# A change to a kernel

A Trainium2 kernel in raw Bass. Each change is traced through the code before it is run; then its result is given, and at the end why.

## The inputs

The reference program's inputs, by name, type and shape:

~~~text
x: float32 [16, 112, 256]
ctx_1024: float32 [16, 375, 256]
mask_Bx1xSxS2_if1: int32 [16, 1, 112, 375]
L0_attn_Wq: float32 [256, 256]
L0_attn_bq: float32 [256]
L0_attn_Wk: float32 [256, 256]
L0_attn_bk: float32 [256]
L0_attn_Wv: float32 [256, 256]
L0_attn_bv: float32 [256]
L0_attn_Wo: float32 [256, 256]
L0_xattn_Wq: float32 [256, 256]
L0_xattn_bq: float32 [256]
L0_xattn_Wk: float32 [256, 256]
L0_xattn_bk: float32 [256]
L0_xattn_Wv: float32 [256, 256]
L0_xattn_bv: float32 [256]
L0_xattn_Wo: float32 [256, 256]
L0_xattn_bo: float32 [256]
L0_ffn_gate_w: float32 [1024, 256]
L0_ffn_up_w: float32 [1024, 256]
L0_ffn_down_w: float32 [256, 1024]
L0_ffn_s_in: float32 [1]
L0_ffn_s_in_down: float32 [1]
~~~

## The kernel

This version passes the check below. Parts that the changes do not touch are left out, as marked.

~~~python
from contextlib import ExitStack
import concourse.bass as bass
from concourse import mybir
FP32, BF16, I32 = mybir.dt.float32, mybir.dt.bfloat16, mybir.dt.int32
RMAX = bass.bass_isa.ReduceOp.max
ALU, ACT, AX = mybir.AluOpType, mybir.ActivationFunctionType, mybir.AxisListType
B, TOK, D = 16, 112, 256
H, DH = 16, 16
KEYS = 375
NKC, KP = 3, 125
FF = 1024
P = 128
NE = D // P
HM = H // NE
NPAIR = H // 2
BLK = 16
NT = B * TOK // P
# ... lines 18 to 22 left out
FP4_MAX, FP8_MAX = 6.0, 448.0
FP4_SHIFT = 2.0 ** 22 * (1 + 2.0 ** -7)
FP8_SHIFT = 2.0 ** 20 * (1 + 2.0 ** -7)
FP8_TINY, FP8_STEP = 2.0 ** -6, 2.0 ** -9
# ... lines 27 to 39 left out
def wait(eng, sem, value):
    if isinstance(value, int) and value <= 0:
        return
    eng.wait_ge(sem, value)
def decoder_layer(nc, x, ctx_in, mask, a_wq, a_bq, a_wk, a_bk, a_wv, a_bv, a_wo,
                  c_wq, c_bq, c_wk, c_bk, c_wv, c_bv, c_wo, c_bo,
                  w_gate, w_up, w_down, s_in, s_in_down, out):
    with ExitStack() as stack:
        attention = ExitStack()
        def sb(name, shape, dt=FP32):
            return attention.enter_context(nc.sbuf_tensor(name, shape, dt))
# ... lines 51 to 98 left out
        rden, oT = sa("rden", [P, NE, TOK]), sa("oT", [P, NE, TOK])
# ... lines 100 to 103 left out
        w_sc, w_su, w_dq, w_inv = (sa("w_" + n, [P, WBK]) for n in ("sc", "su", "dq", "inv"))
# ... lines 105 to 109 left out
        y_ps = my_ps[0:TOK, D:2 * D]
        v_ps = xv_ps[0:TOK, D:2 * D]
        s = {n: sem("a_" + n) for n in (
            "zeroed", "made", "aux", "rows", "link_d", "link_p", "stats", "rstd", "shift", "w_ps", "w_sb", "bv_cols", "bv_ps",
            "bv_row", "xn", "biased", "xnT_ps", "xnT", "qk_ps", "qz", "v_ps", "v", "s1_ps", "max", "mT_ps", "mT", "s2_ps",
            "exp", "pv", "oT", "y_ps", "y_read", "w_max", "w_gmax", "w_inv", "w_t", "w_mag", "w_r", "w_q")}
# ... lines 116 to 129 left out
        with nc.Block() as block:
# ... lines 131 to 158 left out
            def _(pool):
                pool.memset(identf[:], 0.0).then_inc(s["link_p"], 1)
                pool.memset(identb[:], 0.0).then_inc(s["link_p"], 1)
                pool.memset(own2[:], SCALE).then_inc(s["link_p"], 1)
                pool.wait_ge(s["link_p"], 3)
# ... lines 164 to 211 left out
                for t in range(B + LAG + 1):
                    if t < B:
                        pool.wait_ge(s["xn"], t + 1)
                        pool.tensor_tensor(xs[:, t, :], xs[:, t, :], bv_row[:], ALU.add).then_inc(s["biased"], 1)
# ... lines 216 to 219 left out
                    if 0 <= i < WN and not second:
                        pool.wait_ge(s["w_inv"], i + 1)
                        pool.tensor_tensor(in_blocks(w_t[:]), in_blocks(weight_part(raw_w, 0, i)), over_blocks(w_inv[:]),
                                           ALU.mult).then_inc(s["w_t"], 1)
                    if 0 <= i < WN and second:
                        pool.wait_ge(s["w_r"], i + 1)
                        pool.tensor_tensor(in_blocks(weight_part(q_w, 0, i)), in_blocks(w_r[:]),
                                           over_blocks(w_sc8[:, i % 2]), ALU.mult).then_inc(s["w_q"], 1)
            @block.vector
            def _(dve):
                link = Links(dve, s["link_d"])
# ... lines 231 to 238 left out
                def statistics(g):
# ... lines 240 to 246 left out
                    dve.tensor_scalar(varp[:, g * XG:(g + 1) * XG], mv[:, g * XG:(g + 1) * XG, 1], EPS, None, ALU.add
                                      ).then_inc(s["stats"], 1)
                def shift(g):
                    dve.wait_ge(s["rstd"], g + 1)
                    part = mv[:, g * XG:(g + 1) * XG, 0]
                    dve.scalar_tensor_tensor(out=part, in0=part, scalar=-1.0, in1=rstd[:, g * XG:(g + 1) * XG, 0],
                                             op0=ALU.mult, op1=ALU.mult).then_inc(s["shift"], 1)
# ... lines 254 to 257 left out
                for n in range(2):
                    dve.tensor_scalar(bq_own[:, n], abq[:], own2[:, n:n + 1], None, ALU.mult)
                dve.tensor_scalar(bv_cols[:], abv[:].unsqueeze(2).to_broadcast([P, NE, TOK]), 1.0, None, ALU.mult
                                  ).then_inc(s["bv_cols"], 1)
                def row_max(b, u):
                    dve.wait_ge(s["s1_ps"], b + 1)
                    wait(dve, s["mT_ps"], b)
                    dve.tensor_reduce(mpad[:].rearrange("p g (j r) -> p j g r", r=32)[:, 2 * u:2 * u + 2, :, 2],
                                      s_ps[0:TOK, 2 * u:2 * u + 2, 0:4 * TOK].rearrange("p j (g k) -> p j g k", g=4),
                                      AX.X, ALU.max, negate=True).then_inc(s["max"], 1)
                def outputs(b):
                    dve.wait_ge(s["pv"], b + 1)
                    wait(dve, s["y_ps"], b)
                    link(dve.reciprocal(rden[:].rearrange("p c q -> p (c q)"), ho_ps[:, NE * TOK:2 * NE * TOK]))
                    dve.tensor_tensor(oT[:].rearrange("p c q -> p (c q)"), ho_ps[:, 0:NE * TOK],
                                      rden[:].rearrange("p c q -> p (c q)"), ALU.mult).then_inc(s["oT"], 1)
                def residual(b):
                    dve.wait_ge(s["y_ps"], b + 1)
                    dve.wait_ge(s["biased"], b + 1)
                    dve.tensor_tensor(xs[:, b, :], y_ps, xs[:, b, :], ALU.add).then_inc(s["y_read"], 1)
# ... lines 278 to 280 left out
                def global_scales():
                    dve.wait_ge(s["w_gmax"], 1)
                    dve.wait_ge(ld_g, 32)
                    link(dve.reciprocal(glob[:], gmax[:]))
                    link(dve.tensor_scalar(glob[:], glob[:], FP8_MAX * FP4_MAX, None, ALU.mult))
                    dve.tensor_scalar(g6w[:], glob[:], 1.0 / FP4_MAX, None, ALU.mult)
                    dve.tensor_scalar(rgw[:], glob[:], 1.0 + 2.0 ** -22, None, ALU.mult)
                    dve.tensor_scalar(alpha[:, 2:3], glob[:, 2:3], gs[:, 1:2], None, ALU.mult)
                    link(dve.tensor_scalar(alpha[:, 0:2], glob[:, 0:2], gs[:, 0:1], None, ALU.mult))
                    dve.reciprocal(alpha[:], alpha[:])
                    link(dve.reciprocal(rgw[:], rgw[:]))
                def weight_scales(i):
                    n = i // 2
                    half = slice(i % 2 * WBK, (i % 2 + 1) * WBK)
                    link(dve.tensor_scalar(w_sc[:], w_amax[:, n, half], g6w[:, n:n + 1], FP8_MAX, ALU.mult, ALU.min))
                    link(dve.tensor_scalar(w_sm[:], w_sc[:], FP8_TINY, FP8_SHIFT, ALU.max, ALU.mult))
                    link(dve.tensor_tensor(w_su[:], w_sc[:], w_sm[:], ALU.add))
                    wait(dve, s["w_q"], i - 1)
                    link(dve.tensor_tensor(w_sc8[:, i % 2], w_su[:], w_sm[:], ALU.subtract))
                    link(dve.tensor_scalar(w_dq[:], w_sc8[:, i % 2], FP8_STEP, rgw[:, n:n + 1], ALU.max, ALU.mult))
                    wait(dve, s["w_t"], i)
                    dve.reciprocal(w_inv[:], w_dq[:]).then_inc(s["w_inv"], 1)
                def weight_rounded(i):
                    dve.wait_ge(s["w_mag"], i + 1)
                    link(dve.scalar_tensor_tensor(out=w_t[:], in0=w_mag[:], scalar=FP4_SHIFT, in1=w_t[:],
                                                  op0=ALU.max, op1=ALU.add))
                    wait(dve, s["w_q"], i)
                    link(dve.scalar_tensor_tensor(out=w_r[:], in0=w_mag[:], scalar=FP4_SHIFT, in1=w_t[:],
                                                  op0=ALU.max, op1=ALU.subtract))
                    dve.tensor_scalar(w_r[:], w_r[:], FP4_MAX, -FP4_MAX, ALU.min, ALU.max).then_inc(s["w_r"], 1)
                def weights(t):
                    if 2 <= t < 5:
                        dve.wait_ge(ld_f, 48)
                        link(dve.tensor_reduce(w_amax[:, t - 2], in_blocks(raw_w[:, t - 2]), AX.X, ALU.max,
                                               apply_absolute_value=True))
                        if t == 4:
                            dve.tensor_reduce(wmax[:], w_amax[:], AX.X, ALU.max).then_inc(s["w_max"], 1)
# ... lines 318 to 337 left out
            def _(act):
# ... lines 339 to 345 left out
                def normal(b):
                    act.wait_ge(s["shift"], b // XG + 1)
                    wait(act, s["xnT_ps"], b - 1)
                    act.activation(xn[:, b % 2], xs[:, b, :], ACT.Identity, bias=mv[:, b, 0:1],
                                   scale=rstd[:, b, 0:1]).then_inc(s["xn"], 1)
# ... lines 351 to 357 left out
                for t in range(B + LAG + 1):
# ... lines 359 to 369 left out
                    if 0 <= b < B:
# ... lines 371 to 374 left out
                        wait(act, s["pv"], b)
# ... lines 376 to 378 left out
                    if t < B:
                        act.wait_ge(s["qk_ps"], t + 1)
                        wait(act, s["s2_ps"], t - 2)
                        for m in range(NE):
                            act.activation(kT[:, t % 3, m], qk_ps[:, (NE + m) * TOK:(NE + m + 1) * TOK], ACT.Identity,
                                           bias=abk[:, m:m + 1])
                        for g in range(4):
                            m, n = g // 2, g % 2
                            last = act.activation(qz[:, t % 3, g], qk_ps[:, m * TOK:(m + 1) * TOK], ACT.Identity,
                                                  bias=bq_own[:, n, m:m + 1], scale=own2[:, n:n + 1])
                        last.then_inc(s["qz"], 1)
                        if t == 0:
                            act.wait_ge(s["bv_ps"], 1)
                            act.copy(bv_row[:], y_ps).then_inc(s["bv_row"], 1)
                        act.wait_ge(s["v_ps"], t + 1)
                        wait(act, s["pv"], t - 3)
# ... lines 395 to 398 left out
                    if 0 <= i < WN and not second:
                        act.wait_ge(s["w_t"], i + 1)
                        act.activation(w_mag[:], w_t[:], ACT.Abs, scale=FP4_SHIFT).then_inc(s["w_mag"], 1)
            @block.tensor
            def _(pe):
# ... lines 404 to 439 left out
                def head_outputs(b):
                    pe.wait_ge(s["exp"], 2 * b + 2)
                    pe.wait_ge(s["v"], b + 1)
                    wait(pe, s["oT"], b)
# ... lines 444 to 455 left out
                    last.then_inc(s["pv"], 1)
# ... lines 457 to 480 left out
                def project(b):
                    pe.wait_ge(s["oT"], b + 1)
                    wait(pe, s["mT"], min(b + 2, B))
                    for c in range(NE):
                        last = pe.matmul(y_ps, oT[:, c], woT[:, c, :], start=(c == 0), stop=(c == NE - 1))
                    last.then_inc(s["y_ps"], 1)
# ... lines 487 to 490 left out
                for t in range(B + LAG + 1):
# ... lines 492 to 516 left out
                    if t == 0:
                        pe.wait_ge(s["w_sb"], 4)
                        pe.wait_ge(s["bv_cols"], 1)
                        for c in range(NE):
                            last = pe.matmul(y_ps, bv_cols[:, c], woT[:, c, :], start=(c == 0), stop=(c == NE - 1))
                        last.then_inc(s["bv_ps"], 1)
        one.close()
        def deviations(var_sem, pow_sem, shift_sem):
            with nc.Block() as block:
                @block.vector
                def _(dve):
                    dve.tensor_scalar(varp[:], mv[:, :, 1], EPS, None, ALU.add).then_inc(var_sem, 1)
                    dve.wait_ge(pow_sem, 1)
                    dve.scalar_tensor_tensor(out=mv[:, :, 0], in0=mv[:, :, 0], scalar=-1.0, in1=rstd[:, :, 0],
                                             op0=ALU.mult, op1=ALU.mult).then_inc(shift_sem, 1)
# ... lines 532 to 536 left out
        NPT = NT // 2
        HC = 2 * FF
        HBK, XBK = HC // BLK, 2 * D // BLK
# ... lines 540 to 547 left out
        oT = sb("oT", [P, 2, NE, TOK])
# ... lines 549 to 556 left out
        x_stat, x_mv = sb("x_stat", [P, NT, 6]), sb("x_mv", [P, NT, 2])
        x_varp, x_rstd, x_shift_t, x_half = (sb(n, [P, NT]) for n in ("x_varp", "x_rstd", "x_sh", "x_half"))
        g6, rg = sb("g6", [P, 2]), sb("rg", [P, 2])
        g6_x = sb("g6_x", [P, XBK])
        rg_x = sb("rg_x", [P, XBK])
        x_unit, x_t = sb("x_unit", [P, 2 * D]), sb("x_t", [P, 2 * D])
        x_mag, x_r = sb("x_mag", [P, 2 * D], BF16), sb("x_r", [P, 2 * D], BF16)
        x_amax, x_sc, x_su, x_dq, x_inv = (sb("x_" + n, [P, XBK]) for n in ("amax", "sc", "su", "dq", "inv"))
        x_sm, x_sc8 = sb("x_sm", [P, XBK], BF16), sb("x_sc8", [P, XBK], BF16)
        qx = sb("qx", [P, NT, D], BF16)
        gateT, upT = sb("gateT", [P, NE, FF], BF16), sb("upT", [P, NE, FF], BF16)
        downT = sb("downT", [P, FF // P, D], BF16)
        unit = sb("unit", [P, 2, HC])
        unit_t = work[:, 0:HC]
        mag = work[:, HC:HC + HC // 2].bitcast(BF16)
        r16 = work[:, HC + HC // 2:2 * HC].bitcast(BF16)
        qv = sb("qv", [P, 2, HC], BF16)
        silu = sb("silu", [P, 2, FF])
# ... lines 575 to 582 stand in the diff
        wide = attention.enter_context(nc.psum_tensor("wide", [P, 2, 512], FP32))
        gate_ps, up_ps = scores[:, 0:2], scores[:, 2:4]
        xT_ps = wide[:, 0].bitcast(BF16)[:, 0:2 * D].rearrange("p (a c t) -> p a c t", a=2, c=NE)
        hT_ps = wide[:, 1].bitcast(BF16).rearrange("p (c t) -> p c t", c=FF // P)
        y_ps = small[:].rearrange("p (a d) -> p a d", a=2)
# ... lines 588 to 594 stand in the diff
            dst = (gateT, upT, downT)[i // 2][:].rearrange("p a b -> p (a b)")
            return dst[:, i % 2 * FF:(i % 2 + 1) * FF]
        def pair_output(h):
            c, j = h // 2 // 4, h // 2 % 4
            return head_out[32 * j:32 * j + 32, c * TOK:(c + 1) * TOK]
        def pair_values(rows, r, kc, h):
            return v[0:rows, r, kc, h // 2, h % 2:h % 2 + 2, :].rearrange("p s d -> p (s d)")
        def blocks(ap):
            return ap.rearrange("p (n s) -> p n s", s=BLK)
        def spread(ap, n):
            return ap.unsqueeze(2).to_broadcast([P, n, BLK])
        def pieces():
            for b in range(B):
                row = 0
                while row < TOK:
                    tile, off = (b * TOK + row) // P, (b * TOK + row) % P
                    n = min(TOK - row, P - off)
                    yield b, row, tile, off, n
                    row += n
        def last_batch(p):
            return (2 * P * (p + 1) - 1) // TOK
        def pair_begun(n):
# ... lines 617 to 629 stand in the diff
        x_in = [sem(f"x_in{p}") for p in range(NPT)]
        stored = [sem(f"stored{r}") for r in range(2)]
        with nc.Block() as block:
            @block.sync
            def _(sp):
                for n in range(B + 2):
                    if n + 1 >= 2 and n + 1 < B:
                        wait(sp, s["ctxT_ps"], n)
                        load_context(sp, n + 1, (n + 1) % 2)
                        wait(sp, s["pen"], n)
                        load_mask(sp, n + 1, (n + 1) % 2)
                    if n >= 2:
                        sp.wait_ge(s["x2"], n - 1)
# ... lines 643 to 656 left out
            def _(dve):
                link = Links(dve, s["link_d"])
# ... lines 659 to 661 left out
                def value_bias():
                    rest = cbv
                    for n in range(3):
                        link(dve.tensor_copy(bv_part[:], rest[:]))
                        last = dve.tensor_copy(bv_parts[32 * n:32 * n + 1, :], bv_part[32 * n:32 * n + 1, :])
                        if n < 2:
                            link(dve.tensor_tensor(bv_rest[:], rest[:], bv_part[:], ALU.subtract))
# ... lines 669 to 671 left out
                dve.tensor_scalar(g6[:], gs[:], 1.0 / FP4_MAX, None, ALU.mult)
                link(dve.tensor_scalar(rg[:], gs[:], 1.0 + 2.0 ** -22, None, ALU.mult))
                link(dve.reciprocal(rg[:], rg[:]))
                dve.tensor_scalar(g6_x[:], g6[:, 0:1].to_broadcast([P, XBK]), 1.0, None, ALU.mult)
                dve.tensor_scalar(rg_x[:], rg[:, 0:1].to_broadcast([P, XBK]), 1.0, None, ALU.mult).then_inc(s["consts"], 1)
                def weight_piece(i):
                    dve.wait_ge(s["wT_ps"], i + 1)
                    dve.tensor_copy(weight_half(i), wT_ps(i)).then_inc(s["w_sb"], 1)
                def key_max(q, kc):
                    b, r, _ = q
                    wait(dve, s["s_ps"], 3 * b + kc + 1)
                    dve.tensor_reduce(negmax[0:KP, :],
                                      scores[0:KP, :, 0:4 * TOK].rearrange("p j (h t) -> p t j h", h=4),
                                      AX.XY, ALU.max, negate=True).then_inc(s["max"], 1)
                def head_sum(q, kc, u):
# ... lines 687 to 689 left out
                    link(dve.tensor_reduce(den[0:KP, kc, half], ex2[0:KP, kc, :, half, :].rearrange("p g t s -> p t g s"),
                                           AX.XY, ALU.add))
                def inverse(q, kc):
                    b, r, _ = q
                    dve.reciprocal(rden[0:KP, kc, :], den[0:KP, kc, :]).then_inc(s["rden"], 1)
                def penalty(q):
# ... lines 696 to 698 left out
                    dve.tensor_scalar(pen[:, r], mask_sb[:, r].rearrange("t u (p c) -> t u c p", c=NKC), 0, PEN,
                                      ALU.is_equal, ALU.mult).then_inc(s["pen"], 1)
                def residual(q):
                    b, r, _ = q
                    wait(dve, s["y_ps"], b + 1)
                    wait(dve, s["biased"], b + 1)
                    dve.tensor_tensor(xs[:, b, :], small[0:TOK, 0:D], xs[:, b, :], ALU.add).then_inc(s["x2"], 1)
# ... lines 706 to 710 left out
                def x_variance(p):
                    for t in (2 * p, 2 * p + 1):
                        last = dve.bn_aggr(x_mv[:, t, :], x_stat[:, t, :])
                    link(last)
                    dve.tensor_scalar(x_varp[:, 2 * p:2 * p + 2], x_mv[:, 2 * p:2 * p + 2, 1], EPS, None, ALU.add
                                      ).then_inc(s["x_var"], 1)
                def x_shift(p):
                    dve.wait_ge(s["x_rstd"], p + 1)
                    dve.scalar_tensor_tensor(out=x_shift_t[:, 2 * p:2 * p + 2], in0=x_mv[:, 2 * p:2 * p + 2, 0], scalar=-1.0,
                                             in1=x_rstd[:, 2 * p:2 * p + 2], op0=ALU.mult, op1=ALU.mult
                                             ).then_inc(s["x_shift"], 1)
                def x_block_max(p):
                    dve.wait_ge(s["x_norm"], 2 * p + 2)
                    dve.tensor_reduce(x_amax[:], blocks(x_unit[:]), AX.X, ALU.max,
                                      apply_absolute_value=True).then_inc(s["x_amax"], 1)
                def x_inverse(p):
                    dve.wait_ge(s["x_dq"], p + 1)
                    wait(dve, s["x_t"], p)
                    dve.reciprocal(x_inv[:], x_dq[:]).then_inc(s["x_inv"], 1)
                def x_shifted(p):
                    dve.wait_ge(s["x_mag"], p + 1)
                    dve.scalar_tensor_tensor(out=x_t[:], in0=x_mag[:], scalar=FP4_SHIFT, in1=x_t[:],
                                             op0=ALU.max, op1=ALU.add).then_inc(s["x_sum"], 1)
                def x_rounded(p):
                    dve.wait_ge(s["x_sum"], p + 1)
                    wait(dve, s["x_q"], p)
                    link(dve.scalar_tensor_tensor(out=x_r[:], in0=x_mag[:], scalar=FP4_SHIFT, in1=x_t[:],
                                                  op0=ALU.max, op1=ALU.subtract))
                    dve.tensor_scalar(x_r[:], x_r[:], FP4_MAX, -FP4_MAX, ALU.min, ALU.max).then_inc(s["x_r"], 1)
                def scales(p):
                    if p == 0:
                        dve.wait_ge(s["wide_read"], 3 * B)
# ... lines 743 to 758 stand in the diff
                    dve.wait_ge(s["up_ps"], n)
                    wait(dve, s["t"], 2 * p - 2)
                    dve.scalar_tensor_tensor(
                        out=unit[:, p % 2, a * FF:(a + 1) * FF].rearrange("p (c f) -> p c f", c=2), in0=up_ps,
                        scalar=alpha[:, 1:2], in1=silu[:, a].rearrange("p (c f) -> p c f", c=2),
                        op0=ALU.mult, op1=ALU.mult).then_inc(s["hidden"], 1)
                def rounded(p):
                    for a in range(2):
                        c = slice(a * FF, (a + 1) * FF)
                        dve.wait_ge(s["mag"], 2 * p + a + 1)
                        last = dve.scalar_tensor_tensor(out=unit_t[:, c], in0=mag[:, c], scalar=FP4_SHIFT,
                                                        in1=unit_t[:, c], op0=ALU.max, op1=ALU.add)
                    link(last)
                    wait(dve, s["qh"], 2 * p)
                    link(dve.scalar_tensor_tensor(out=r16, in0=mag, scalar=FP4_SHIFT, in1=unit_t,
                                                  op0=ALU.max, op1=ALU.subtract))
                    dve.tensor_scalar(r16, r16, FP4_MAX, -FP4_MAX, ALU.min, ALU.max).then_inc(s["clipped"], 1)
                def rounded_last():
                    p = NPT - 1
                    parts = [(slice(a * FF, (a + 1) * FF), slice(a * HBK // 2, (a + 1) * HBK // 2)) for a in range(2)]
                    dve.wait_ge(s["inv"], p + 1)
                    for c, bs in parts:
                        dve.tensor_tensor(blocks(unit_t[:, c]), blocks(unit[:, p % 2, c]), spread(inv[:, bs], HBK // 2),
                                          ALU.mult).then_inc(s["t"], 1)
                    for a, (c, bs) in enumerate(parts):
                        dve.wait_ge(s["mag"], 2 * p + a + 1)
                        dve.wait_ge(s["qh"], 2 * p)
                        link(dve.scalar_tensor_tensor(out=unit_t[:, c], in0=mag[:, c], scalar=FP4_SHIFT,
                                                      in1=unit_t[:, c], op0=ALU.max, op1=ALU.add))
                        link(dve.scalar_tensor_tensor(out=r16[:, c], in0=mag[:, c], scalar=FP4_SHIFT, in1=unit_t[:, c],
# ... lines 789 to 795 stand in the diff
                    dve.wait_ge(s["d_ps"], p + a + 1)
                    dve.wait_ge(stored[p % 2], 16 * (p // 2))
                    dve.scalar_tensor_tensor(out=ores[:, p % 2, a], in0=y_last[a], scalar=alpha[:, 2:3],
                                             in1=xt[:, 2 * p + a, :], op0=ALU.mult, op1=ALU.add).then_inc(s["out"], 1)
                def output(p):
                    dve.wait_ge(s["d_ps"], p + 1)
                    wait(dve, stored[p % 2], 16 * (p // 2))
                    dve.scalar_tensor_tensor(out=ores[:, p % 2], in0=y_ps, scalar=alpha[:, 2:3],
                                             in1=xt[:, 2 * p:2 * p + 2, :], op0=ALU.mult, op1=ALU.add
                                             ).then_inc(s["out"], 1)
                for n in range(-1, B):
                    new, now, old, older = (in_turn(n + i) for i in (1, 0, -1, -2))
                    first, second, third, fourth = (pair_begun(n - i) for i in range(4))
# ... lines 809 to 816 left out
                    if second is not None:
                        x_shift(second)
# ... lines 819 to 829 left out
                    if second is not None:
                        x_block_max(second)
                    if third is not None:
                        x_inverse(third)
                    if fourth is not None:
                        x_shifted(fourth)
# ... lines 836 to 848 left out
                    if fourth is not None:
                        x_rounded(fourth)
                    if now:
                        head_sum(now, 1, 1)
                        inverse(now, 1)
                final = in_turn(B - 1)
                head_sum(final, 2, 0)
                head_sum(final, 2, 1)
                inverse(final, 2)
                hidden(0, 0)
                residual(in_turn(B - 2))
                hidden(0, 1)
                for k in range(1, NPT + 1):
                    scales(k - 1)
                    if k < NPT:
                        hidden(k, 0)
# ... lines 865 to 891 stand in the diff
                        x_statistics(NPT - 1)
                        x_variance(NPT - 1)
                rounded_last()
                output(NPT - 2)
                output_last(0)
                output_last(1)
            @block.scalar
            def _(act):
                def half_exp(q, kc, i):
                    b, r, _ = q
                    wait(act, s["sm_ps"], 6 * b + 2 * kc + i + 1)
                    wait(act, s["pv"], 3 * b + kc - 2)
# ... lines 904 to 906 left out
                def normal(b):
                    wait(act, s["xnT_ps"], b - 1)
                    act.activation(xn[:, b % 2], xs[:, b, :], ACT.Identity, bias=mv[:, b, 0:1],
                                   scale=rstd[:, b, 0:1]).then_inc(s["xn"], 1)
# ... lines 911 to 920 left out
                def values(q):
                    b, r, _ = q
                    wait(act, s["v_ps"], b + 1)
                    wait(act, s["pv"], 3 * b - 3)
# ... lines 925 to 927 left out
                def queries(q):
# ... lines 929 to 931 left out
                    for m in range(NE):
                        last = act.activation(qT[:, r, m], small[:, m * TOK:(m + 1) * TOK],
                                              ACT.Identity, bias=cbq[:, m:m + 1])
                    last.then_inc(s["small_read"], 1)
                def output_copy(q):
                    b, r, _ = q
                    wait(act, s["pv"], 3 * b + 3)
                    wait(act, s["y_ps"], b - 1)
                    act.copy(oT[:, r].rearrange("p g t -> p (g t)"), head_out[:, 0:NE * TOK]).then_inc(s["oT"], 1)
                def keys(q, m):
                    b, r, _ = q
                    wait(act, s["k_ps"], 2 * b + m + 1)
                    wait(act, s["s_ps"], 3 * b - 3)
                    last = act.activation(kT[:, r, m], wide[:, m, 0:KEYS], ACT.Identity, bias=cbk[:, m:m + 1])
                    if m == NE - 1:
                        last.then_inc(s["wide_read"], 1)
                def x_normal(p):
                    act.wait_ge(s["x_shift"], p + 1)
                    wait(act, s["x_t"], p)
                    for a in range(2):
# ... lines 952 to 957 stand in the diff
                    act.activation(x_mag[:], x_t[:], ACT.Abs, scale=FP4_SHIFT).then_inc(s["x_mag"], 1)
                def input_T_copy(p):
                    act.wait_ge(s["xT_ps"], p + 1)
                    wait(act, s["up_ps"], 2 * p)
                    act.copy(xT[:], xT_ps).then_inc(s["xT"], 1)
                def gated(p, a):
                    n = 2 * p + a
                    act.wait_ge(s["gate_ps"], n + 1)
                    wait(act, s["hidden"], n - 1)
                    act.activation(silu[:, a].rearrange("p (c f) -> p c f", c=2), gate_ps, ACT.Silu,
                                   scale=alpha[:, 0:1]).then_inc(s["silu"], 1)
                def magnitude(p, a):
                    c = slice(a * FF, (a + 1) * FF)
                    act.wait_ge(s["t"], 2 * p + a + 1)
                    act.activation(mag[:, c], unit_t[:, c], ACT.Abs, scale=FP4_SHIFT).then_inc(s["mag"], 1)
# ... lines 973 to 977 left out
                for n in range(-1, B):
# ... lines 979 to 984 left out
                    if second is not None:
                        x_normal(second)
# ... lines 987 to 992 left out
                    if third is not None:
                        x_magnitude(third)
                    if n == B - 1:
                        input_T_copy(0)
                    if new:
                        queries(new)
                    if old:
                        output_copy(old)
                    if new:
                        keys(new, 0)
                        keys(new, 1)
                    if now:
                        half_exp(now, 2, 0)
                        half_exp(now, 2, 1)
                    if n + 2 < B:
                        normal(n + 2)
# ... lines 1009 to 1014 stand in the diff
                    if k >= 2:
                        hidden_T_copy(k - 2, 0)
                    if k == 1:
# ... lines 1018 to 1025 stand in the diff
                        magnitude(k - 1, 0)
# ... lines 1027 to 1037 stand in the diff
                def normalise(q, kc):
                    b, r, _ = q
                    wait(pool, s["rden"], 3 * b + kc + 1)
                    over = rden[0:KP, kc, :].unsqueeze(1).unsqueeze(3).to_broadcast([KP, NPAIR, TOK, 2])
                    pool.tensor_tensor(ex2[0:KP, kc], ex2[0:KP, kc], over, ALU.mult).then_inc(s["prob"], 1)
                def own_queries(q):
                    b, r, _ = q
                    wait(pool, s["s_ps"], 3 * b - 3)
                    wait(pool, s["small_read"], 2 * b + 2)
                    pool.tensor_tensor(qz[:, r], qT[:, r].unsqueeze(2).to_broadcast([P, NE, 2, TOK]),
                                       own2[:].unsqueeze(1).unsqueeze(3).to_broadcast([P, NE, 2, TOK]),
                                       ALU.mult).then_inc(s["qz"], 1)
                def output_bias(q):
                    b, r, _ = q
                    pool.wait_ge(s["xn"], b + 1)
                    pool.tensor_tensor(xs[:, b, :], xs[:, b, :], cbo[:], ALU.add).then_inc(s["biased"], 1)
                def x_deviation(p):
                    pool.wait_ge(s["x_var"], p + 1)
                    c = slice(2 * p, 2 * p + 2)
                    pool.tensor_tensor(x_rstd[:, c], x_varp[:, c], x_half[:, c], ALU.pow).then_inc(s["x_rstd"], 1)
                def x_scales(p):
                    pool.wait_ge(s["x_amax"], p + 1)
                    wait(pool, s["x_inv"], p)
                    link(pool.tensor_tensor(x_sc[:], x_amax[:], g6_x[:], ALU.mult))
                    link(pool.tensor_scalar(x_sc[:], x_sc[:], FP8_MAX, None, ALU.min))
                    link(pool.tensor_scalar(x_sm[:], x_sc[:], FP8_TINY, FP8_SHIFT, ALU.max, ALU.mult))
                    link(pool.tensor_tensor(x_su[:], x_sc[:], x_sm[:], ALU.add))
                    wait(pool, s["x_q"], p)
                    link(pool.tensor_tensor(x_sc8[:], x_su[:], x_sm[:], ALU.subtract))
# ... lines 1067 to 1079 stand in the diff
                    if p == 0:
                        pool.wait_ge(s["pv"], 3 * B)
                    for a in range(2):
                        c, bs = slice(a * FF, (a + 1) * FF), slice(a * HBK // 2, (a + 1) * HBK // 2)
                        pool.tensor_tensor(blocks(unit_t[:, c]), blocks(unit[:, p % 2, c]), spread(inv[:, bs], HBK // 2),
                                           ALU.mult).then_inc(s["t"], 1)
                def product(p):
                    pool.wait_ge(s["clipped"], p + 1)
# ... lines 1088 to 1094 stand in the diff
                    new, now, old = in_turn(n + 1), in_turn(n), in_turn(n - 1)
                    begun, earlier, earliest = pair_begun(n - 1), pair_begun(n - 2), pair_begun(n - 4)
                    if begun is not None:
                        x_deviation(begun)
                    if earliest is not None:
                        x_product(earliest)
                    if earlier is not None:
                        x_scales(earlier)
                    if old:
                        normalise(old, 2)
                    if earlier is not None:
                        x_units(earlier)
                    if now:
                        normalise(now, 0)
                    if new:
                        own_queries(new)
                        output_bias(new)
                    if now:
                        normalise(now, 1)
                x_deviation(NPT - 2)
                normalise(in_turn(B - 1), 2)
                for k in range(1, NPT + 1):
                    if k == 2:
# ... lines 1118 to 1137 stand in the diff
                def small_free():
                    wait(pe, s["small_read"], acts.value())
                    wait(pe, s["x2"], projects.value())
                    wait(pe, s["w_sb"], pieces_read.value())
                def wide_free():
                    wait(pe, s["wide_read"], wide_uses.value())
                    wide_uses.n += 1
                def penalties(q, kc, i):
                    b, r, _ = q
                    wait(pe, s["exp"], 6 * b + 2 * kc - 1 + i)
                    for u in range(2):
                        for n in range(2):
                            bank = scores[0:KP, 2 * i + n, 0:4 * TOK].rearrange("p (a t) -> p a t", t=TOK)
                            pe.matmul(bank[:, :, u * HALF:(u + 1) * HALF], pen[64 * n:64 * n + HALF, r, u, kc, :],
# ... lines 1152 to 1173 left out
                def head_outputs(q, kc, chunk):
                    b, r, _ = q
                    if chunk == 0:
                        wait(pe, s["prob"], 3 * b + kc + 1)
                        wait(pe, s["wide_read"], values_read(b))
                        if kc == 0:
                            wait(pe, s["oT"], b)
# ... lines 1181 to 1188 left out
                    if chunk == NE - 1:
                        last.then_inc(s["pv"], 1)
# ... lines 1191 to 1207 left out
                def weight_T(i):
# ... lines 1209 to 1214 left out
                    for j in range(FF // P):
# ... lines 1216 to 1220 left out
                        last = pe.transpose(wT_ps(i)[:, j * P:(j + 1) * P], src, identb[:])
                    last.then_inc(s["wT_ps"], 1)
# ... lines 1223 to 1248 left out
                def project(q):
                    b, r, _ = q
                    wait(pe, s["oT"], b + 1)
                    small_free()
                    projects.n += 1
                    for c in range(NE):
                        last = pe.matmul(small[0:TOK, 0:D], oT[:, r, c, :], cwo[:, c, :],
                                         start=(c == 0), stop=(c == NE - 1))
                    last.then_inc(s["y_ps"], 1)
                def x_T(p):
                    pe.wait_ge(s["x_q"], p + 1)
# ... lines 1260 to 1288 left out
                def hidden_T(p, a):
                    n = 2 * p + a
                    pe.wait_ge(s["qh"], n + 1)
                    wait(pe, s["hT"], n)
                    for c in range(FF // P):
                        last = pe.transpose(hT_ps[:, c, :], qv[:, p % 2, a * FF + c * P:a * FF + (c + 1) * P], identb[:])
                    last.then_inc(s["hT_ps"], 1)
                def down(p, a):
# ... lines 1297 to 1301 left out
                    for c in range(FF // P):
                        last = pe.matmul(y_last[a] if p == NPT - 1 else y_ps[:, a, :], hT[:, a, c, :], downT[:, c, :],
# ... lines 1304 to 1420 left out
~~~

## The check

Each version is built for the chip and then run in the instruction-level simulator with its race detector on. The run must end, and the outputs must be finite and agree with the reference within bounds. A version can fail by a data race, a semaphore race, a deadlock, NaN or inf, wrong values, a read of memory that it has not written, or a refusal by the build. The simulator fills memory that was never written with NaN and refuses most reads of bytes that still belong to an earlier tile. The race detector takes semaphore waits and drains, with what follows from them, as order. Queue order serves between TensorE's matmuls and transposes, except in the row-tile case below; on another engine it does not order a compute instruction's write after an earlier compute instruction's read, whatever the distance. It also counts as data races, when nothing orders them, two engines on one PSUM bank and 32-partition quadrant, reads included; two matmuls from different row tiles of one tiling mode into one bank and quadrant; and two Pool instructions in which different Q7 cores both read or both write the same 16 partitions, the cores being counted from each operand's start partition. A wait on an engine's compute instruction covers its earlier compute instructions. Most reads of SBUF or PSUM bytes last written under another tensor's name are refused, padding included.

## Change 1, to the kernel above

~~~diff
--- before.py
+++ after.py
@@ -575,8 +575,9 @@
         xT = sb("xT", [P, 2, NE, P], BF16)
         hT = sb("hT", [P, 2, FF // P, P], BF16)
         ores = sb("ores", [P, 2, 2, D])
-        inv = sb("b_inv", [P, HBK])
-        sm, sc8 = sb("b_sm", [P, HBK], BF16), sb("b_sc8", [P, 2, HBK], BF16)
+        inv = sb("b_inv", [P, HBK + XBK])
+        sm, sc8 = sb("b_sm", [P, HBK + XBK], BF16), sb("b_sc8", [P, 3, HBK + XBK], BF16)
+        x_minus = sb("x_minus", [P, 2])
         scores = attention.enter_context(nc.psum_tensor("scores", [P, 4, 512], FP32))
         head_out = attention.enter_context(nc.psum_tensor("head_out", [P, 512], FP32))
         small = attention.enter_context(nc.psum_tensor("small", [P, 512], FP32))
@@ -588,7 +589,7 @@
         y_last = (small[:, 0:D], head_out[:, 0:D])
         def scale_parts(p):
             bank = wide[:, 1] if p == 0 else head_out
-            return (bank[:, n * HBK:(n + 1) * HBK] for n in range(4))
+            return (bank[:, n * (HBK + XBK):(n + 1) * (HBK + XBK)] for n in (0, 1, 2, 0))
         def wT_ps(i):
             return (scores[:, 0], head_out[:], head_out[:], small[:], small[:], small[:])[i].bitcast(BF16)
         def weight_half(i):
@@ -617,13 +618,13 @@
             return next((p for p in range(NPT - 1) if last_batch(p) + 2 == n), None)
         def in_turn(b):
             return (b, b % 2, b // 2) if 0 <= b < B else None
-        WT = 6
+        joined = {0: NPT - 2, 2: NPT - 1}
         def values_read(b):
             return 3 * b + 3
         s = {n: sem("c_" + n) for n in (
             "xn", "biased", "pen", "xnT_ps", "small_read", "q_ps", "qz",
             "ctxT_ps", "wide_read", "k_ps", "v_ps", "s_ps", "max", "sm_ps", "exp", "rden", "prob",
-            "pv", "oT", "y_ps", "x2", "wT_ps", "link_d", "link_p",
+            "pv", "oT", "y_ps", "x2", "wT_ps", "link_d", "link_p", "link_a",
             "bv_parts", "w_sb", "consts", "x_var", "x_rstd", "x_shift", "x_norm", "x_amax", "x_dq", "x_inv", "x_t", "x_mag", "x_sum", "x_r", "x_q",
             "xT_ps", "xT", "gate_ps", "up_ps", "silu", "hidden", "inv", "t", "mag", "clipped", "qh",
             "hT_ps", "hT", "d_ps", "out")}
@@ -743,16 +744,27 @@
                     if p == 1:
                         dve.wait_ge(s["oT"], B)
                     b_amax, b_sc, b_su, b_dq = scale_parts(p)
+                    n = HBK
+                    if p in joined:
+                        n = HBK + XBK
+                        dve.wait_ge(s["x_norm"], 2 * joined[p] + 2)
+                        dve.tensor_reduce(b_amax[:, HBK:n], blocks(x_unit[:]), AX.X, ALU.max, apply_absolute_value=True)
                     dve.wait_ge(s["hidden"], 2 * p + 2)
-                    link(dve.tensor_reduce(b_amax, blocks(unit[:, p % 2]), AX.X, ALU.max, apply_absolute_value=True))
-                    link(dve.tensor_scalar(b_sc, b_amax, g6[:, 1:2], FP8_MAX, ALU.mult, ALU.min))
-                    link(dve.tensor_scalar(sm[:], b_sc, FP8_TINY, FP8_SHIFT, ALU.max, ALU.mult))
-                    link(dve.tensor_tensor(b_su, b_sc, sm[:], ALU.add))
-                    wait(dve, s["qh"], 2 * p - 2)
-                    link(dve.tensor_tensor(sc8[:, p % 2], b_su, sm[:], ALU.subtract))
-                    link(dve.tensor_scalar(b_dq, sc8[:, p % 2], FP8_STEP, rg[:, 1:2], ALU.max, ALU.mult))
+                    link(dve.tensor_reduce(b_amax[:, 0:HBK], blocks(unit[:, p % 2]), AX.X, ALU.max, apply_absolute_value=True))
+                    if p in joined:
+                        dve.tensor_scalar(b_sc[:, HBK:n], b_amax[:, HBK:n], g6[:, 0:1], FP8_MAX, ALU.mult, ALU.min)
+                    link(dve.tensor_scalar(b_sc[:, 0:HBK], b_amax[:, 0:HBK], g6[:, 1:2], FP8_MAX, ALU.mult, ALU.min))
+                    link(dve.tensor_scalar(sm[:, 0:n], b_sc[:, 0:n], FP8_TINY, FP8_SHIFT, ALU.max, ALU.mult))
+                    link(dve.tensor_tensor(b_su[:, 0:n], b_sc[:, 0:n], sm[:, 0:n], ALU.add))
+                    wait(dve, s["qh"], 2 * p - 4)
+                    link(dve.tensor_tensor(sc8[:, p % 3, 0:n], b_su[:, 0:n], sm[:, 0:n], ALU.subtract))
+                    if p in joined:
+                        dve.tensor_scalar(b_dq[:, HBK:n], sc8[:, p % 3, HBK:n], FP8_STEP, rg[:, 0:1], ALU.max, ALU.mult)
+                    link(dve.tensor_scalar(b_dq[:, 0:HBK], sc8[:, p % 3, 0:HBK], FP8_STEP, rg[:, 1:2], ALU.max, ALU.mult))
                     wait(dve, s["t"], 2 * p)
-                    dve.reciprocal(inv[:], b_dq).then_inc(s["inv"], 1)
+                    if p in joined:
+                        dve.wait_ge(s["x_t"], joined[p])
+                    dve.reciprocal(inv[:, 0:n], b_dq[:, 0:n]).then_inc(s["inv"], 1)
                 def hidden(p, a):
                     n = 2 * p + a + 1
                     dve.wait_ge(s["silu"], n)
@@ -789,7 +801,7 @@
                                                       op0=ALU.max, op1=ALU.subtract))
                         link(dve.tensor_scalar(r16[:, c], r16[:, c], FP4_MAX, -FP4_MAX, ALU.min, ALU.max))
                         dve.wait_ge(s["hT_ps"], 2 * p - 2)
-                        dve.tensor_tensor(blocks(qv[:, p % 2, c]), blocks(r16[:, c]), spread(sc8[:, p % 2, bs], HBK // 2),
+                        dve.tensor_tensor(blocks(qv[:, p % 2, c]), blocks(r16[:, c]), spread(sc8[:, p % 3, bs], HBK // 2),
                                           ALU.mult).then_inc(s["qh"], 1)
                 def output_last(a):
                     p = NPT - 1
@@ -865,27 +877,12 @@
                     if k >= 3:
                         output(k - 3)
                     if k == 1:
-                        x_shift(NPT - 2)
-                        x_shifted(NPT - 3)
-                        x_rounded(NPT - 3)
                         residual(final)
-                    if k == 2:
-                        x_inverse(NPT - 2)
-                        x_shift(NPT - 1)
-                    if k == 3:
-                        x_shifted(NPT - 2)
-                        x_rounded(NPT - 2)
-                    if k == 4:
-                        x_inverse(NPT - 1)
-                    if k == 5:
-                        x_shifted(NPT - 1)
-                        x_rounded(NPT - 1)
                     if k < NPT:
                         hidden(k, 1)
-                    if k == 1:
-                        x_block_max(NPT - 2)
-                    if k == 3:
-                        x_block_max(NPT - 1)
+                    if k in (1, 2, 4):
+                        x_shifted(NPT - 3 + k // 2)
+                        x_rounded(NPT - 3 + k // 2)
                     if k < NPT:
                         rounded(k - 1)
                     if k == 1:
@@ -952,6 +949,14 @@
                         t = 2 * p + a
                         act.activation(x_unit[:, a * D:(a + 1) * D], xt[:, t, :], ACT.Identity,
                                        bias=x_shift_t[:, t:t + 1], scale=x_rstd[:, t:t + 1]).then_inc(s["x_norm"], 1)
+                def x_shift_of(p):
+                    act.wait_ge(s["x_rstd"], p + 1)
+                    act.activation(x_minus[:], x_rstd[:, 2 * p:2 * p + 2], ACT.Identity, scale=-1.0).then_inc(s["link_a"], 1)
+                    act.wait_ge(s["link_a"], p - (NPT - 2) + 1)
+                    for a in range(2):
+                        t = 2 * p + a
+                        last = act.activation(x_shift_t[:, t:t + 1], x_mv[:, t, 0:1], ACT.Identity, scale=x_minus[:, a:a + 1])
+                    last.then_inc(s["x_shift"], 1)
                 def x_magnitude(p):
                     act.wait_ge(s["x_t"], p + 1)
                     wait(act, s["x_r"], p)
@@ -1009,6 +1014,8 @@
                 gated(0, 0)
                 gated(0, 1)
                 input_T_copy(1)
+                x_shift_of(NPT - 2)
+                x_normal(NPT - 2)
                 for k in range(1, NPT + 2):
                     if k < NPT:
                         gated(k, 0)
@@ -1018,8 +1025,11 @@
                         output_copy(in_turn(B - 1))
                     if k < NPT:
                         gated(k, 1)
-                    if k == 1:
-                        x_normal(NPT - 2)
+                    if k == 2:
+                        x_shift_of(NPT - 1)
+                        x_normal(NPT - 1)
+                    if k in (2, 4):
+                        x_magnitude(NPT - 3 + k // 2)
                     if k >= 2:
                         hidden_T_copy(k - 2, 1)
                     if k - 1 < NPT:
@@ -1027,11 +1037,6 @@
                         magnitude(k - 1, 1)
                     if 1 <= k < NPT - 1:
                         input_T_copy(k + 1)
-                    if k == 2:
-                        x_magnitude(NPT - 2)
-                        x_normal(NPT - 1)
-                    if k == 4:
-                        x_magnitude(NPT - 1)
             @block.gpsimd
             def _(pool):
                 link = Links(pool, s["link_p"])
@@ -1067,13 +1072,19 @@
                     link(pool.tensor_scalar(x_dq[:], x_sc8[:], FP8_STEP, None, ALU.max))
                     pool.tensor_tensor(x_dq[:], x_dq[:], rg_x[:], ALU.mult).then_inc(s["x_dq"], 1)
                 def x_units(p):
-                    pool.wait_ge(s["x_inv"], p + 1)
+                    over = x_inv[:]
+                    if p < NPT - 2:
+                        pool.wait_ge(s["x_inv"], p + 1)
+                    else:
+                        pool.wait_ge(s["inv"], 2 * (p - (NPT - 2)) + 1)
+                        over = inv[:, HBK:HBK + XBK]
                     wait(pool, s["x_r"], p)
-                    pool.tensor_tensor(blocks(x_t[:]), blocks(x_unit[:]), spread(x_inv[:], XBK), ALU.mult).then_inc(s["x_t"], 1)
+                    pool.tensor_tensor(blocks(x_t[:]), blocks(x_unit[:]), spread(over, XBK), ALU.mult).then_inc(s["x_t"], 1)
                 def x_product(p):
+                    by = x_sc8[:] if p < NPT - 2 else sc8[:, 2 * (p - (NPT - 2)), HBK:HBK + XBK]
                     pool.wait_ge(s["x_r"], p + 1)
                     pool.tensor_tensor(blocks(qx[:, 2 * p:2 * p + 2, :].rearrange("p a d -> p (a d)")), blocks(x_r[:]),
-                                       spread(x_sc8[:], XBK), ALU.mult).then_inc(s["x_q"], 1)
+                                       spread(by, XBK), ALU.mult).then_inc(s["x_q"], 1)
                 def units(p):
                     pool.wait_ge(s["inv"], p + 1)
                     wait(pool, s["clipped"], p)
@@ -1088,7 +1099,7 @@
                     wait(pool, s["hT_ps"], 2 * p - 2)
                     for a in range(2):
                         c, bs = slice(a * FF, (a + 1) * FF), slice(a * HBK // 2, (a + 1) * HBK // 2)
-                        pool.tensor_tensor(blocks(qv[:, p % 2, c]), blocks(r16[:, c]), spread(sc8[:, p % 2, bs], HBK // 2),
+                        pool.tensor_tensor(blocks(qv[:, p % 2, c]), blocks(r16[:, c]), spread(sc8[:, p % 3, bs], HBK // 2),
                                            ALU.mult).then_inc(s["qh"], 1)
                 pool.wait_ge(s["consts"], 1)
                 for n in range(-1, B):
@@ -1118,20 +1129,12 @@
                         x_deviation(NPT - 1)
                     if k >= 2:
                         product(k - 2)
+                    if k in (2, 3, 5):
+                        x_product(NPT - 3 + k // 2)
+                    if k in (2, 4):
+                        x_units(NPT - 3 + k // 2)
                     if k < NPT:
                         units(k - 1)
-                    if k == 1:
-                        x_product(NPT - 3)
-                        x_scales(NPT - 2)
-                    if k == 2:
-                        x_units(NPT - 2)
-                    if k == 3:
-                        x_product(NPT - 2)
-                        x_scales(NPT - 1)
-                    if k == 4:
-                        x_units(NPT - 1)
-                    if k == 5:
-                        x_product(NPT - 1)
             @block.tensor
             def _(pe):
                 acts, projects, wide_uses, pieces_read = Count(), Count(), Count(), Count()
~~~

### Trace

1. Hunks in order.
- `inv`, `sm`, `sc8` widen to HBK + XBK columns. `sc8` gets three slots. `x_minus` [P, 2] is new.
- `scale_parts` uses a pitch of HBK + XBK in bank `wide[:, 1]` or `head_out`, and its fourth part reuses offset 0.
- `WT` goes. `joined = {0: NPT - 2, 2: NPT - 1}` and semaphore `link_a` are new.
- DVE `scales(p)` takes over the x block scales of the joined pairs.
- `rounded_last` and Pool's `product` index `sc8` with `p % 3`.
- The DVE tail loop drops its `x_shift`, `x_inverse` and `x_block_max` calls and moves `x_shifted` and `x_rounded`.
- Act gains `x_shift_of` and moves `x_normal` and `x_magnitude`.
- Pool's `x_units` and `x_product` choose other operands for late pairs. The Pool tail loop has new trip conditions.

2. Constants: D = 256 and FF = 1024, so HC = 2048, HBK = 128, XBK = 32, NT = 14, NPT = 7. Thus `joined` is {0: 5, 2: 6}. The PSUM parts start at columns 0, 160, 320 and 0, and the last ends at 480 of 512 fp32, inside one bank. SBUF growth is 128 B for `inv`, 64 for `sm`, 448 for `sc8` and 8 for `x_minus`, about 650 B per partition. The total cannot be formed from the printed lines.

3. Does `b_dq` at the place of `b_amax` destroy live data? `b_amax` is last read by the two `b_sc` instructions. The second is inside `link`, and a wait on a compute instruction covers earlier compute instructions of that engine. The `sm`, `b_su` and `sc8` links follow before `b_dq` is written. The alias is closed by `link(dve.tensor_scalar(b_sc[:, 0:HBK], ...))`.

4. `x_shift_of(5)` on Act: are its inputs ready? It waits `x_rstd` >= 6, which Pool raises after `x_var`, which DVE raises after the linked `bn_aggr`, so `x_mv` is ordered too. `x_minus` is written, then `act.wait_ge(s["link_a"], 1)` passes before it is read. The second call waits for 2. The second write of `x_minus` follows `x_normal(5)`'s wait `x_shift` >= 6, which covers the earlier reads. Those waits also order the DVE increments of `x_shift` (1 to 5) before Act's sixth, since Act's `x_normal(4)` waited for 5. No race appears here.

5. Which pair does each engine reach in the loop `n` from -1 to 15? `last_batch` gives 2, 4, 6, 9, 11, 13, 15. Hence `pair_begun` returns 0 at 4, 1 at 6, 2 at 8, 3 at 11, 4 at 13 and 5 at 15.
- Pool: `earlier` is `pair_begun(n - 2)`, so `x_scales(4)` and `x_units(4)` run at n = 15. `earliest` is `pair_begun(n - 4)`, so `x_product(3)` runs at n = 15, and pair 4 would need n = 17.
- DVE: `fourth` is defined as `pair_begun(n - 3)`, so pair 4 would need n = 16, and `x_shifted(4)` is left to the tail.

After the loops `x_t` stands at 5 increments (pairs 0 to 4), `x_q` at 4 (pairs 0 to 3), and `x_r` at 4. Pair 4's product is still owed by the Pool tail.

6. DVE tail: `if k in (1, 2, 4)` with `NPT - 3 + k // 2` gives 4 + 0 = 4, 4 + 1 = 5 and 4 + 2 = 6. Those are the three owed pairs. Act tail: `k in (2, 4)` gives `x_magnitude(5)` and `x_magnitude(6)`, which agrees.

7. Pool tail: does the same expression serve `if k in (2, 3, 5): x_product(NPT - 3 + k // 2)`? At k = 2 it is 4 + 1 = 5, at k = 3 it is 4 + 1 = 5, and at k = 5 it is 4 + 2 = 6. Pair 5 is named twice and pair 4 never. The removed block had `x_product(NPT - 3)` at k = 1, and no other printed Pool line calls it.

8. What does Pool do at k = 2? It passes `x_deviation(6)` and `product(0)`, then enters `x_product(5)`, which executes `pool.wait_ge(s["x_r"], p + 1)`, so `x_r` >= 6. The only increment of `x_r` is the last instruction of `x_rounded`. DVE's k = 1 call `x_rounded(4)` waits `x_sum` >= 5 and `x_q` >= 4, both obtainable, and brings `x_r` to 5. The sixth comes from `x_rounded(5)` at DVE k = 2.

9. Can `x_rounded(5)` run? Before it, `x_shifted(5)` waits `x_mag` >= 6, raised by Act's `x_magnitude(5)`. That waits `act.wait_ge(s["x_t"], p + 1)`, so `x_t` >= 6. `x_t` is raised only in `x_units`, and `x_units(5)` is the next statement on Pool, after `x_product(5)` in the same trip. Pool issues in order and stands at the `x_r` wait. The cycle is Pool `x_r` 6, DVE `x_mag` 6, Act `x_t` 6, Pool. Act stops even sooner, at `x_normal(6)`, whose `wait(act, s["x_t"], p)` also needs 6.

10. A second block is independent of this one: `x_rounded(5)` has `wait(dve, s["x_q"], p)`, so `x_q` >= 5, while only 4 products have been made because pair 4 was skipped. On TensorE `x_T(4)` waits `x_q` >= 5 as well. Even a different order of the two Pool calls in trip 2 would leave `x_q` at 4.

11. Does something else fail before this point? `scales(0)` waits `x_norm` >= 12, met by `x_normal(5)` ahead of Act's k loop, and `x_t` >= 5, met at n = 15. It writes `inv` columns 128 to 159 before `x_units(5)` would read them under `inv` >= 1. `scales(1)` writes only `inv[:, 0:128]`. `scales(2)` waits `x_t` >= 6 before overwriting the x columns. The reduce into `b_amax[:, 128:160]` of `head_out` at p = 2 touches columns that `scales(1)` left alone.

12. The three-slot `sc8`: slots 0 and 2 hold x scales for pairs 5 and 6, matching `2 * (p - (NPT - 2))`. `scales(3)` would refill slot 0 only in columns 0 to 127, under `qh` >= 2. The x columns survive, so nothing is found there.

13. Weighing: the wait cycle at Pool's k = 2 is certain on every schedule, since each semaphore in it has a single kind of producer and every link is printed. No race or unwritten read was found ahead of it. The forecast is a deadlock with Pool waiting on `x_r`, DVE on `x_mag` and Act on `x_t`.

Verdict before the run: it deadlocks (chance of passing: 2 in 100).

### Result

The version deadlocked.

~~~text
DeadlockException: Deadlock detected!
simulate(): machine quiescent with 25 timeline(s) still parked — deadlock:
  core 0 I-2759: parked on SemWait { wait: SyncWait { sync_type: semaphore, id: 212, ant_name: Some("c_out"), wait_mode: sem_ge_imm, wait_value: Some(1), wait_reg: None }, receive_overhead_ns: 0 }
  core 0 I-3530: parked on SemWait { wait: SyncWait { sync_type: semaphore, id: 194, ant_name: Some("c_x_mag"), wait_mode: sem_ge_imm, wait_value: Some(6), wait_reg: None }, receive_overhead_ns: 7 }
  core 0 I-4480: parked on SemWait { wait: SyncWait { sync_type: semaphore, id: 193, ant_name: Some("c_x_t"), wait_mode: sem_ge_imm, wait_value: Some(6), wait_reg: None }, receive_overhead_ns: 8 }
  core 0 I-4885: parked on SemWait { wait: SyncWait { sync_type: semaphore, id: 196, ant_name: Some("c_x_r"), wait_mode: sem_ge_imm, wait_value: Some(6), wait_reg: None }, receive_overhead_ns: 35 }
  core 0 I-7796: parked on SemWait { wait: SyncWait { sync_type: semaphore, id: 210, ant_name: Some("c_hT"), wait_mode: sem_ge_imm, wait_value: Some(2), wait_reg: None }, receive_overhead_ns: 29 }
[cut]
~~~

## Trying a fix

Steps 7 to 10 found it: the message's `c_x_r` 6 is Pool in `x_product(5)`, `c_x_mag` 6 is DVE and `c_x_t` 6 is Act. A repair must supply pair 4's product at k = 1, which also removes trip 2's early call. The list is cut.

~~~diff
--- before.py
+++ after.py
@@ -1130,5 +1130,5 @@
                     if k >= 2:
                         product(k - 2)
-                    if k in (2, 3, 5):
+                    if k in (1, 3, 5):
                         x_product(NPT - 3 + k // 2)
                     if k in (2, 4):
~~~

With trips 1, 3 and 5 the expression gives pairs 4, 5 and 6. Pair 4 needs `x_r` 5 from DVE's trip 1; pair 5 then follows `x_units(5)`, and `x_q` reaches 5 before `x_rounded(5)`. The new risk is that `units(0)` now stands behind `x_product(4)`, so a left-out TensorE wait could close another cycle. DVE's `rounded(0)` already came after `hidden(1, 1)`, which makes that unlikely. A race hidden behind the deadlock remains possible. Chance of passing: 85 in 100.

The patched version passed the check.

The pass confirms that pair 4's missing product and trip 2's early wait were the fault, and the patch cures it. It was not run on a chip. What is given up: `units(0)` now stands behind `x_product(4)`, so it cannot overlap DVE's `x_rounded(4)`. Calling it after `units(k - 1)` at k = 1, as before the change, is another place. The repair's "must" was too strict: by the printed lines, a call for pair 4 at k = 2 ahead of `x_units(5)`, with pair 5's call left to k = 3, would meet the same waits. The order of TensorE's left-out lines was not checked for them. The forecast's TensorE risk was a guess at left-out lines.

## Why change 1 failed

The rule comes from the code: Pool issues its waits in order, so a wait must not stand ahead of the work that its own producer needs. Before the change, `x_product(NPT - 3)` at k = 1 and `x_units(NPT - 2)` at k = 2 both came before `x_product(NPT - 2)` at k = 3.

A chip would be harmed (not run): the Trainium skill's page on debugging hangs names an unsatisfiable set of semaphore waits as a cause of hangs.

The trace in hindsight. The forecast was right. Step 7 decided it by evaluating the pair index at every listed trip, and steps 8 and 9 carried it to the wait cycle that the message shows. The counts in step 5, the shortage in step 10 and the sums in step 2 hold. Step 8's claim that pair 4's waits are obtainable rests partly on Act's left-out loop lines; the DVE park bears it out. The second block of step 10 is gone in the patched version. Its pass also settles, for the checker, the doubts on `scale_parts`, the `sc8` slots and `link_a`.

To carry over. When separate calls in an unrolled tail are folded into one index expression, evaluate it at every trip listed and check that each pair owed after the main loop appears exactly once in each stage that still owes it, then that no wait stands ahead of work that its own producer needs.
